# A change to a kernel

A Trainium2 kernel in raw Bass. Each change is traced through the code before it is run; then its result is given, and at the end why.

## The inputs

From the reference program:

~~~python
kernel_name = 'mk_flamingo_gated_d1_seqx_r4_95a286'
~~~

The reference program's inputs, by name, type and shape:

~~~text
x: float32 [8, 512, 256]
ctx_1024: float32 [8, 512, 256]
g_xattn: float32 [1]
g_ffn: float32 [1]
L0_xattn_Wq: float32 [256, 256]
L0_xattn_bq: float32 [256]
L0_xattn_Wk: float32 [256, 256]
L0_xattn_bk: float32 [256]
L0_xattn_Wv: float32 [256, 256]
L0_xattn_bv: float32 [256]
L0_xattn_Wo: float32 [256, 256]
L0_xattn_bo: float32 [256]
L0_ffn_clip_x: float32 [1]
L0_ffn_clip_down: float32 [1]
L0_ffn_w_gate: float32 [704, 256]
L0_ffn_w_up: float32 [704, 256]
L0_ffn_w_down: float32 [256, 704]
~~~

## The kernel

This version passes the check below. Parts that the changes do not touch are left out, as marked.

~~~python
from contextlib import ExitStack
import numpy as np
import concourse.bass as bass
from concourse import mybir
F32 = mybir.dt.float32
BF16 = mybir.dt.bfloat16
I16 = mybir.dt.int16
ALU = mybir.AluOpType
ACT = mybir.ActivationFunctionType
AX = mybir.AxisListType
B, S, D = 8, 512, 256
H, HD = 16, 16
INNER = 704
P = 128
NT = B * S // P
# ... lines 16 to 36 left out
DMA = 16
# ... lines 38 to 53 left out
def build(nc, a, scratch, out_dram):
    top = ExitStack()
    with top:
# ... lines 57 to 60 left out
        def sem(name):
            return top.enter_context(nc.semaphore(name))
        X = sb(top, "X", [P, NT, D])
        V = sb(top, "V", [P, NT, D])
# ... lines 65 to 119 left out
        def x1_rstd(pool, k, hf):
            T = TPB * (B - 2 + k) + 2 * hf
            pool.wait_ge(tail_moments, 2 * k + hf + 1)
            nc.gpsimd.tensor_tensor(spread1[:, k, 2 * hf:2 * hf + 2], moments1[:, k, 2 * hf:2 * hf + 2, 1], ln_const[:, 2, 0:2], ALU.add).then_inc(tail_step, 1)
            pool.wait_ge(tail_step, 2 * k + hf + 1)
            nc.gpsimd.tensor_tensor(rstd[:, T:T + 2], spread1[:, k, 2 * hf:2 * hf + 2], ln_const[:, 3, 0:2], ALU.pow).then_inc(tail_scaled, 1)
        def x1_variance(pool, b):
# ... lines 127 to 130 left out
            nc.gpsimd.tensor_tensor(ln_tmp[1][:], ln_tmp[0][:], ln_const[:, 2, :], ALU.add).then_inc(ln_step, 1)
# ... lines 132 to 143 left out
        NLOAD = 2 * NTERM * DMA
        def load_unit(sp, b, g, which=(0, 1)):
            both = ((k6[g], TERMS_K, 2), (q6[g], TERMS_Q, 0))
            for dst, terms, c0 in (both[w] for w in which):
                for t, n in enumerate(terms):
                    src = scratch[n, c0 + g // 2, (g % 2) * 64:(g % 2) * 64 + 64, bass.ds(b * S, S)]
                    sp.dma_start(dst[t * HD:(t + 1) * HD, :, :], src.rearrange("(h d) t -> d h t", d=HD)).then_inc(unit_in[g], DMA)
# ... lines 151 to 210 left out
        NSTORE = 3 * DMA
        def rope(dve, b, i):
# ... lines 213 to 218 left out
            nc.vector.scalar_tensor_tensor(work[:, i, 0, :], src[:, h, :], bias[:, i:i + 1], cs[:, 0, :], ALU.add, ALU.mult)
            o = i + 1 - 2 * h
            nc.vector.scalar_tensor_tensor(work[:, i, 1, :], src[:, 1 - h, :], bias[:, o:o + 1], cs[:, 1, :], ALU.add, ALU.mult).then_inc(rot_ready, 1)
        def rope_sum(eng, ns, b, i):
            eng.wait_ge(rot_ready, 4 * b + i + 1)
            ns.tensor_tensor(work[:, i, 0, :], work[:, i, 0, :], work[:, i, 1, :], ALU.add if i % 2 else ALU.subtract)\
# ... lines 225 to 249 left out
        def store(sp, b, i):
            sp.wait_ge(mid_ready, 4 * b + i + 1)
            sp.wait_ge(lo_ready, 4 * b + i + 1)
            for n in range(3):
                sp.dma_start(scr_rows[n, 1 - i // 2, i % 2, :, :, bass.ds(b * S, S)], parts[:, i, n, :]).then_inc(stored[i], DMA)
# ... lines 255 to 262 left out
        with nc.Block() as block:
            @block.sync
            def _(sp):
                ctx_v = a["ctxT"].rearrange("(c p) t -> p c t", p=P)
                x_v = a["x"].rearrange("(t p) d -> p t d", p=P)
                def load_x(b, arrived):
                    tiles = bass.ds(TPB * b, TPB)
                    sp.dma_start(X[:, tiles, :], x_v[:, tiles, :]).then_inc(arrived, DMA)
                def load_ctx(b):
                    if b >= 2:
                        sp.wait_ge(v_ready, 2 * (b - 1))
                    sp.dma_start(ctx[b % 2][:], ctx_v[:, :, b * S:(b + 1) * S]).then_inc(ctx_in[b % 2], DMA)
# ... lines 275 to 286 left out
                def load_late(lo, hi):
                    for dst, src in late[lo:hi]:
                        sp.dma_start(dst, src).then_inc(late_in, DMA)
                UNITS = {3: (0, 0), 4: (0, 1), 5: (1, 0), 6: (1, 1)}
                def body(b):
                    for i in range(3):
                        store(sp, b - 1, i)
                    if b + 2 < B:
                        load_ctx(b + 2)
                    store(sp, b - 1, 3)
                    if b > 1:
                        load_late(4 * (b - 2), 4 * (b - 1))
                    if b == 3:
                        for i in range(4):
                            sp.wait_ge(stored[i], NSTORE)
                    if b in UNITS:
                        load_unit(sp, 0, UNITS[b][0], (UNITS[b][1],))
                sp.dma_start(wk[:], a["wkT"].rearrange("(c p) n -> p c n", p=P)).then_inc(k_in, DMA)
                load_ctx(0)
                load_x(0, x0_in)
                sp.dma_start(bias[:], a["bkq"]).then_inc(bias_in, DMA)
                sp.dma_start(cs[:], a["rope"]).then_inc(bias_in, DMA)
                sp.dma_start(wv[:], a["wvT"].rearrange("(c p) n -> p c n", p=P)).then_inc(v_in, DMA)
                sp.dma_start(wq[:], a["wqT"].rearrange("(c p) n -> p c n", p=P)).then_inc(q_in, DMA)
                load_x(1, x1_in)
                sp.dma_start(gates[:], a["gates"].partition_broadcast(P)).then_inc(gate_in, DMA)
# ... lines 313 to 320 left out
            def _(pe):
                def body(pair, odd):
                    b = 2 * pair + odd
                    pe.wait_ge(ctx_in[odd], DMA * (pair + 1))
                    if is_first(b):
                        pe.wait_ge(k_in, DMA)
# ... lines 327 to 342 left out
                    def project_v():
                        if is_first(b):
                            pe.wait_ge(v_in, DMA)
# ... lines 346 to 358 left out
                    if is_first(b):
                        pe.wait_ge(q_in, DMA)
# ... lines 361 to 387 left out
            def _(act):
                def normalise(b):
                    act.wait_ge(shift_ready, b + 1)
                    wait_if(act, xT_ready, KC * b)
                    for t in range(TPB):
                        T = TPB * b + t
                        nc.scalar.activation(xn[:, t, :], X[:, bass.ds(T, 1), :].rearrange("p o d -> p (o d)"), ACT.Identity,
# ... lines 395 to 423 left out
                act.wait_ge(gate_in, DMA)
# ... lines 425 to 429 left out
            def _(dve):
                def statistics(b, ts):
                    if 0 in ts:
                        if b < 3:
                            dve.wait_ge((x0_in, x1_in, x2_in)[b], DMA)
                        else:
                            dve.wait_ge(x_in, DMA * (B - 3))
                        if b >= 2:
                            dve.wait_ge(moments_ready, b - 1)
                    for t in ts:
                        nc.vector.bn_stats(x_stats[:, b % 2, t, :], X[:, TPB * b + t, :]).then_inc(x_stats_ready, 1)
# ... lines 441 to 473 left out
                dve.wait_ge(bias_in, 2 * DMA)
# ... lines 475 to 479 left out
            def _(pool):
                def scale_and_shift(b):
# ... lines 482 to 484 left out
                    nc.gpsimd.tensor_tensor(x_spread[:], moments[:, b % 2, :, 1], ln_const[:, 2, :], ALU.add).then_inc(x_spread_step, 1)
# ... lines 486 to 519 left out
                pool.wait_ge(late_in, 11 * DMA)
# ... lines 521 to 601 left out
        with nc.Block() as block:
            @block.sync
            def _(sp):
                def max_rows(n, g):
                    sp.wait_ge(mrow_ready, n + 1)
                    for i in range(MROWS):
                        sp.dma_start(q6[g][ROWS + i:ROWS + i + 1, :, :].rearrange("o h (t p) -> o (h t) p", p=P),
                                     mrow[g % 2][i * HPU * TPB:(i + 1) * HPU * TPB, :]).then_inc(mrow_in[g], DMA)
                def body(b):
                    for g in range(UPB):
                        u = UPB * b + g
                        nb, ng = (b + 1, g - 1) if g else (b, 3)
                        if not (is_last(b) and g) and not (is_first(b) and g == 0):
                            sp.wait_ge(st_ready, 16 * u)
                            load_unit(sp, nb, ng)
                        if not (is_last(b) and g == 3):
                            max_rows(u + 1, (g + 1) % UPB)
                load_unit(sp, 0, 2)
                for i in range(3):
                    store(sp, B - 1, i)
                max_rows(0, 0)
                store(sp, B - 1, 3)
                load_unit(sp, 0, 3)
                for i in range(4):
                    sp.wait_ge(stored[i], 2 * NSTORE)
                body(0)
                for i in range(4):
                    sp.wait_ge(stored[i], B * NSTORE)
                with sp.Fori(1, B - 1) as b:
# ... lines 631 to 633 left out
            def _(pe):
# ... lines 635 to 708 left out
                def body(b):
                    for g in range(UPB):
                        u = UPB * b + g
                        pe.wait_ge(mrow_in[g], MROWS * DMA * (b + 1))
# ... lines 713 to 754 left out
            def _(act):
# ... lines 756 to 765 left out
                def x1_total(b, t):
                    act.wait_ge(x1_ready, 2 * b + t // 2 + 1)
                    T = bass.ds(TPB * b + t, 1)
                    nc.scalar.activation(unused[t % 2][:], X[:, T, :].rearrange("p o d -> p (o d)"), ACT.Copy, accum_out=x1_sum[:, T]).then_inc(x1_summed, 1)
                def x1_spread(b, t):
                    act.wait_ge(x1_centred, 2 * b + 2)
                    T = bass.ds(TPB * b + t, 1)
                    nc.scalar.activation(unused[t % 2][:], X[:, T, :].rearrange("p o d -> p (o d)"), ACT.Square, bias=negmean1[:, T],
# ... lines 774 to 804 left out
                for t in range(2):
                    T = TPB * (B - 1) + t
                    nc.scalar.activation(V[:, T, :], X[:, T, :], ACT.Identity, bias=shift1[:, t:t + 1], scale=rstd[:, T:T + 1]).then_inc(tail_half, 1)
            @block.vector
            def _(dve):
                def maxima(b, g, h, j, pair):
                    dve.wait_ge(mx_ready, 8 * (UPB * b + g) + 2 * h + j + 1)
                    lo = h * TPB + 2 * j
                    nc.vector.tensor_reduce(negm[g % 2][:, lo:lo + 2], pair[:], op=ALU.max, axis=AX.X, negate=True).then_inc(mx_read, 1)
# ... lines 814 to 828 left out
                def residual(b, hf):
                    dve.wait_ge(wo_ready, 2 * (b - 1) + hf + 1)
                    dve.wait_ge(xb_ready, b)
                    xt = X[:, bass.ds(TPB * (b - 1) + 2 * hf, 2), :]
                    src = project_bank(b, hf)
                    nc.vector.tensor_tensor(xt, src.rearrange("p (t d) -> p t d", t=2), xt, ALU.add).then_inc(x1_ready, 1)
                def x1_statistics(b, ts):
                    dve.wait_ge(x1_ready, 2 * b + ts[0] // 2 + 1)
                    for t in ts:
                        nc.vector.bn_stats(stats[:, b - (B - 2), t, :], X[:, TPB * b + t, :]).then_inc(tail_stats, 1)
# ... lines 839 to 844 left out
                def x1_normalise(b, hf):
                    k = b - (B - 2)
                    dve.wait_ge(tail_scaled, 2 * k + hf + 1)
                    for t in (2 * hf, 2 * hf + 1):
                        T = TPB * b + t
                        nc.vector.tensor_scalar(V[:, T, :], X[:, T, :], moments1[:, k, t, 0:1], rstd[:, T:T + 1], ALU.subtract, ALU.mult).then_inc(xn_done, 1)
# ... lines 851 to 856 left out
                def body(b):
                    for g in range(UPB):
                        for kt in range(TPB):
# ... lines 860 to 863 left out
                            if kt == 2 and g in (1, 2) and not is_first(b):
                                residual(b, g - 1)
# ... lines 866 to 898 left out
                def weight_maxima(n):
                    if n == 0:
                        dve.wait_ge(late_in, 11 * DMA)
                    if n < NIC:
                        rows = slice(2 * n, 2 * n + 2)
                        nc.vector.tensor_reduce(wmax[:, rows], wf[:, rows, :], op=ALU.max, axis=AX.X, apply_absolute_value=True).then_inc(w_step, 1)
                    elif n < NIC + KC:
                        i = n - NIC
                        nc.vector.tensor_reduce(wmax[:, WD + i:WD + i + 1], wd[:, i, 0:INNER], op=ALU.max, axis=AX.X,
                                                apply_absolute_value=True).then_inc(w_step, 1)
                    elif n == NIC + KC:
# ... lines 910 to 914 left out
                        nc.vector.tensor_scalar(clips[:], clipe[:], 1.0, QMAX, ALU.add, ALU.mult).then_inc(clip_step, 1)
# ... lines 916 to 943 left out
                residual(B, 0)
                x1_statistics(B - 1, (0, 1))
                residual(B, 1)
# ... lines 947 to 958 left out
            def _(pool):
# ... lines 960 to 994 left out
                def prepare_weights(g):
                    if g == 0:
                        pool.wait_ge(w_step, WJOBS)
                    if g < 2:
                        for i in range(NIC * g, NIC * (g + 1)):
                            nc.gpsimd.tensor_scalar(wf[:, i, :], wf[:, i, :], winv[:, i:i + 1], MAGIC, ALU.mult, ALU.add)
                    if g == 2:
                        for c in range(KC):
                            nc.gpsimd.tensor_tensor(diag[:, c, :], ident[:], wscale[:, WD + c:WD + c + 1].broadcast_to([P, P]), ALU.mult).then_inc(diag_ready, 1)
                        for c in range(KC):
                            last = nc.gpsimd.tensor_scalar(wd[:, c, :], wd[:, c, :], winv[:, WD + c:WD + c + 1], MAGIC, ALU.mult, ALU.add)
                        last.then_inc(w_step, 1)
                    if g == 3:
                        pool.wait_ge(w_step, WJOBS + 1)
                        nc.gpsimd.tensor_scalar(wfq[:], wf[:], -MAGIC, 1.0, ALU.add, ALU.mult).then_inc(w_int, 1)
                def body(b):
                    for g in range(UPB):
                        if not (is_last(b) and g == 3):
                            nb, ng = (b, g + 1) if g < 3 else (b + 1, 0)
                            split_max(nb, ng)
                            unit_values(nb, ng)
                        if not (is_first(b) and g == 0):
                            normalise(b, g)
                        if isinstance(b, int) and b == 1 and g == 0:
                            nc.gpsimd.tensor_tensor(woT[:], wo_raw[:], tanhg[:, 0:1].unsqueeze(2).broadcast_to([P, KC, D]), ALU.mult).then_inc(woT_ready, 1)
                        if g == 0 and beyond_second(b):
                            x1_variance(pool, b - 2)
                            x1_normalise(b - 2)
                        if g == 3 and not is_first(b) and not is_last(b):
                            x1_means(pool, b - 1)
                        if isinstance(b, int) and b == 2:
                            prepare_weights(g)
                        if g == 2:
                            for t in range(TPB):
                                xt = X[:, bass.ds(TPB * b + t, 1), :].rearrange("p o d -> p (o d)")
                                last = nc.gpsimd.tensor_tensor(xt, xt, bo_b[:], ALU.add)
                            last.then_inc(xb_ready, 1)
                def x1_normalise(b):
                    pool.wait_ge(x1_scaled, b + 1)
                    tiles = bass.ds(TPB * b, TPB)
                    m, s = (v[:, tiles].unsqueeze(2).broadcast_to([P, TPB, D]) for v in (mean, rstd))
                    nc.gpsimd.tensor_tensor(V[:, tiles, :], X[:, tiles, :], m, ALU.subtract).then_inc(xn_step, 1)
                    pool.wait_ge(xn_step, b + 1)
                    nc.gpsimd.tensor_tensor(V[:, tiles, :], V[:, tiles, :], s, ALU.mult).then_inc(xn_done, TPB)
                pool.wait_ge(v_blank, 4)
                unit_values(0, 0)
                split_max(0, 0)
                pool.wait_ge(wobv_kept, 1)
                nc.gpsimd.tensor_tensor(bo_b[:], bo_b[:], bo_raw[:], ALU.add).then_inc(bo_ready, 1)
                pool.wait_ge(bo_ready, 1)
                pool.wait_ge(tanh_ready, 1)
                nc.gpsimd.tensor_tensor(bo_b[:], bo_b[:], tanhg[:, 0:1].broadcast_to([P, D]), ALU.mult).then_inc(bo_ready, 1)
                pool.wait_ge(bo_ready, 2)
                body(0)
                body(1)
                body(2)
                with pool.Fori(3, B - 1) as b:
                    body(b)
                body(B - 1)
                for hf in range(2):
                    x1_rstd(pool, 0, hf)
                normalise(B, 0)
                for hf in range(2):
                    x1_rstd(pool, 1, hf)
        psB.close()
        psAB.close()
        stB.close()
        mid.close()
        SLOT = [(0, c) for c in range(NI)] + [(None, NI)] + [(1, c) for c in range(NI)]
        GROUPS = [(s, min(s + 2, SLOTS)) for s in range(0, SLOTS, 2)]
        NG = len(GROUPS)
        BY_POOL = (0, 2, 4, 6, 8, 9)
        NPOOL = len(BY_POOL)
        NDVE = SLOTS - NPOOL
        hmax = sb(top, "hmax", [P, PAIRS * NG])
        amax = sb(top, "amax", [P, 2])
        gmax = sb(top, "gmax", [P, 2])
        ascale = sb(top, "ascale", [P, 2])
        ainv = sb(top, "ainv", [P, 2])
        gscale = sb(top, "gscale", [P, 2 * NIC])
        hst = sb(top, "hst", [P, PAIRS * SLOTS, 512])
        stC = ExitStack()
        GR, UR, UBR, HR = 3, 4, 3, 3
        wf_flat = wf[:].rearrange("p r n -> p (r n)")
        wfq_flat = wfq[:].rearrange("p r n -> p (r n)")
        v_flat = V[:].rearrange("p t d -> p (t d)")
        hq_even = sb(stC, "hq_even", [P, SLOTS, 512], BF16)
        sil = [wf_flat[:, 512 * i:512 * (i + 1)] for i in range(UR)]
        xi = [wf_flat[:, 2048 + 512 * i:2048 + 512 * (i + 1)].bitcast(I16).rearrange("p (t d) -> p t d", t=4) for i in range(2)]
        xq = [wf_flat[:, 3072 + 512 * i:3072 + 512 * (i + 1)].bitcast(BF16).rearrange("p (t d) -> p t d", t=4) for i in range(2)]
        xqT = [wfq_flat[:, 1024 * i:1024 * (i + 1)].rearrange("p (c t) -> p c t", c=KC) for i in range(2)]
        upb = [hq_even[:, 2 * i:2 * i + 2, :].rearrange("p s n -> p (s n)").bitcast(F32) for i in range(UBR)]
# ... lines 1087 to 1093 stand in the diff
        u_ps = [banks[:, GR + i, :] for i in range(UR)]
        xqT_ps = banks[:, 7, :].bitcast(BF16).rearrange("p (c t) -> p c t", c=KC)
        xqT0_ps = [banks[:, 7 - c, 0:256].bitcast(BF16) for c in range(KC)]
        spread_ps = banks[:, 7, 0:P]
        y_ps = [banks[:, 2 * i:2 * i + 2, :].rearrange("p o (t d) -> p (o t) d", d=D) for i in range(YR)]
        amax_ready = sem("amax_ready")
        spread_ready = sem("spread_ready")
        gmax_ready = sem("gmax_ready")
        ascale_step = sem("ascale_step")
        ascale_ready = sem("ascale_ready")
        xs_ready = sem("xs_ready")
        xs0_ready = [sem(f"xs0_ready{k}") for k in range(2)]
        xq_ready = sem("xq_ready")
        xqT_ready = sem("xqT_ready")
        xq0_ready = sem("xq0_ready")
        xqT0_ready = sem("xqT0_ready")
        xqT0_kept = sem("xqT0_kept")
        xqT_kept = [sem(f"xqT_kept{k}") for k in range(2)]
        gscale_ready = sem("gscale_ready")
        gu_ready = sem("gu_ready")
        sil_ready = sem("sil_ready")
        upb_ready = sem("upb_ready")
        hg_ready = sem("hg_ready")
        hv_ready = sem("hv_ready")
        hmax_ready = sem("hmax_ready")
        dscale_ready = sem("dscale_ready")
        hs_ready = sem("hs_ready")
        hs_first = sem("hs_first")
        hq_ready = sem("hq_ready")
        y_ready = sem("y_ready")
# ... lines 1124 to 1129 stand in the diff
            return (p, s - ring) if s >= ring else (p - 1, max(t for t in range(per_pair) if t % ring == s))
        def wait_product(eng, p, s):
            if s in BY_POOL:
                eng.wait_ge(hg_ready, NPOOL * p + BY_POOL.index(s) + 1)
            else:
                eng.wait_ge(hv_ready, NDVE * p + sum(t not in BY_POOL for t in range(s + 1)))
        def group_of(s):
            return next(j for j, (lo, hi_) in enumerate(GROUPS) if s < hi_)
        def no_slot(p):
            return isinstance(p, int) and p < 0
        def is_start(p):
            return isinstance(p, int) and p == 0
        def over_pairs(eng, body):
            body(0)
            with eng.Fori(1, PAIRS - 1) as p:
                body(p)
            body(PAIRS - 1)
        def last_pair(p):
            return isinstance(p, int) and p == PAIRS - 1
        with nc.Block() as block:
            @block.tensor
            def _(pe):
                def spread(n):
                    pe.wait_ge(amax_ready, n + 1)
                    nc.tensor.transpose(spread_ps, amax[:, n:n + 1].broadcast_to([P, P]), ident[:]).then_inc(spread_ready, 1)
                def transpose_first():
                    for j in range(2):
                        pe.wait_ge(xq0_ready, j + 1)
                        for kc in range(KC):
                            for t in (2 * j, 2 * j + 1):
                                last = nc.tensor.transpose(xqT0_ps[kc][:, t * P:(t + 1) * P], xq[0][:, t, kc * P:(kc + 1) * P], identb[:])
                            if j == 1:
                                last.then_inc(xqT0_ready, 1)
                def transpose_chunk(p, k):
                    n = 2 * p + k
                    pe.wait_ge(xq_ready, n)
                    if k == 0:
                        wait_if(pe, xqT_kept[1], p)
                    elif is_start(p):
                        pe.wait_ge(xqT0_kept, 2)
                    else:
                        pe.wait_ge(xqT_kept[0], p)
                    for kc in range(KC):
                        for t in range(4):
                            last = nc.tensor.transpose(xqT_ps[:, kc, t * P:(t + 1) * P], xq[k][:, t, kc * P:(kc + 1) * P], identb[:])
                    last.then_inc(xqT_ready, 1)
                def body(p):
                    for s, (ck, c) in enumerate(SLOT):
                        if s == 0:
                            if is_start(p):
                                pe.wait_ge(xqT0_kept, 2)
                            else:
                                pe.wait_ge(xqT_kept[0], p)
                        if s == NI:
                            pe.wait_ge(xqT_kept[1], p + 1)
                        gp, gs = ring_user(p, s, GR)
                        if not no_slot(gp):
                            pe.wait_ge(sil_ready, SLOTS * gp + gs + 1)
                        up, us = ring_user(p, s, UR)
                        if not no_slot(up):
                            if us in BY_POOL:
                                pe.wait_ge(upb_ready, NPOOL * up + BY_POOL.index(us) + 1)
                            else:
                                wait_product(pe, up, us)
                        for dst, w in ((g_ps[s % GR], wgT), (u_ps[s % UR], wuT)):
                            if ck is None:
                                for k in range(2):
                                    lo = NI * P + k * REST
                                    for kc in range(KC):
                                        last = nc.tensor.matmul(dst[k * REST:(k + 1) * REST, :], w[:, kc, lo:lo + REST], xqT[k][:, kc, :],
                                                                start=(kc == 0), stop=(kc == KC - 1))
                            else:
                                for kc in range(KC):
                                    last = nc.tensor.matmul(dst, w[:, kc, c * P:(c + 1) * P], xqT[ck][:, kc, :],
                                                            start=(kc == 0), stop=(kc == KC - 1))
                        last.then_inc(gu_ready, 1)
                        if s == 1:
                            transpose_chunk(p, 1)
                        if s == 7 and not last_pair(p):
                            transpose_chunk(p + 1, 0)
                def down(n):
                    p, k = n // 2, n % 2
                    if n >= YR:
                        pe.wait_ge(y1_ready, n - YR + 1)
                    order = [(s, s - k * (NI + 1)) for s in range(k * (NI + 1), k * (NI + 1) + NI)]
                    order.insert(0 if k else NI, (NI, NI))
                    for i, (s, c) in enumerate(order):
                        pe.wait_ge(hq_ready, NG * p + group_of(s) + 1)
                        lo, hi_ = (k * REST, (k + 1) * REST) if c == NI else (0, P)
                        for t in range(4):
                            mm = nc.tensor.matmul(y_ps[n % YR][:, t, :], hq[p % 2][lo:hi_, s, t * P:(t + 1) * P], wdT[lo:hi_, c, :],
# ... lines 1221 to 1231 left out
                for n in range(NCH):
# ... lines 1233 to 1254 left out
                    lo, hi_ = GROUPS[m % NG]
                    s0 = SLOTS * (m // NG)
                    if m >= HR:
                        act.wait_ge(hq_ready, m - HR + 1)
                    nc.scalar.activation(hi[m % HR][:, 0:hi_ - lo, :], hst[:, s0 + lo:s0 + hi_, :], ACT.Copy, scale=ainv[:, 1:2]).then_inc(hs_ready, 1)
                act.wait_ge(ascale_ready, 1)
                nc.scalar.activation(xi[0][:, 2:4, :], V[:, 2:4, :], ACT.Copy, scale=ainv[:, 0:1]).then_inc(xs0_ready[1], 1)
                nc.scalar.activation(xi[1], V[:, 4:8, :], ACT.Copy, scale=ainv[:, 0:1]).then_inc(xs_ready, 1)
                act.wait_ge(xqT0_ready, 1)
                nc.scalar.activation(xqT[0][:, 0, :], xqT0_ps[0], ACT.Copy).then_inc(xqT0_kept, 1)
                act.wait_ge(gscale_ready, 1)
                over_pairs(act, body)
                act.wait_ge(ascale_ready, 2)
                for m in range(PAIRS * NG):
                    if m != 1:
                        scale_h(m)
            @block.vector
            def _(dve):
                def scales(n):
                    dve.wait_ge(spread_ready, n + 1)
                    nc.vector.tensor_reduce(gmax[:, n:n + 1], spread_ps, op=ALU.max, axis=AX.X).then_inc(gmax_ready, 1)
                    dve.wait_ge(gmax_ready, n + 1)
                    nc.vector.tensor_scalar(ascale[:, n:n + 1], gmax[:, n:n + 1], clips[:, n:n + 1], None, ALU.mult).then_inc(ascale_step, 1)
                    dve.wait_ge(ascale_step, n + 1)
                    nc.vector.reciprocal(ainv[:, n:n + 1], ascale[:, n:n + 1]).then_inc(ascale_ready, 1)
                def scale_x(p, k):
                    nc.vector.tensor_scalar(xi[k], V[:, bass.ds(8 * p + 4 * k, 4), :], ainv[:, 0:1], None, ALU.mult).then_inc(xs_ready, 1)
                def clip_x(p, k):
                    n = 2 * p + k
                    dve.wait_ge(xs_ready, n)
                    if not is_start(p):
                        dve.wait_ge(xqT_ready, 2 * p - 1)
                    nc.vector.tensor_scalar(xq[k], xi[k], QMAX, -QMAX - 1.0, ALU.min, ALU.max).then_inc(xq_ready, 1)
                def keep_chunk(p):
                    dve.wait_ge(xqT_ready, 2 * p + 1)
                    nc.vector.tensor_copy(xqT[1], xqT_ps).then_inc(xqT_kept[1], 1)
                def largest(p, j):
                    lo, hi_ = GROUPS[j]
                    for s in range(lo, hi_):
                        wait_product(dve, p, s)
                    nc.vector.tensor_reduce(hmax[:, bass.ds(NG * p + j, 1)], hst[:, bass.ds(SLOTS * p + lo, hi_ - lo), :], op=ALU.max, axis=AX.XY,
                                            apply_absolute_value=True).then_inc(hmax_ready, 1)
                LARGEST = {1: (1, 4), 2: (1, 5), 3: (0, 0), 5: (0, 1), 7: (0, 2), 9: (0, 3)}
                def largest_of(col, lo, hi_):
                    for s in range(lo, hi_):
                        wait_product(dve, PAIRS - 1, s)
                    nc.vector.tensor_reduce(hmax[:, NG * PAIRS - 2 + col:NG * PAIRS - 1 + col], hst[:, SLOTS * (PAIRS - 1) + lo:SLOTS * (PAIRS - 1) + hi_, :],
                                            op=ALU.max, axis=AX.XY, apply_absolute_value=True).then_inc(hmax_ready, 1)
                def body(p):
                    for s, (ck, c) in enumerate(SLOT):
                        if s == SLOTS - 1 and last_pair(p):
                            largest_of(0, SLOTS - 3, SLOTS - 2)
                        if s not in BY_POOL:
                            n = SLOTS * p + s
                            dve.wait_ge(sil_ready, n + 1)
                            nc.vector.scalar_tensor_tensor(hst[:, bass.ds(n, 1), :].rearrange("p o t -> p (o t)"), u_ps[s % UR],
                                                           gscale[:, NIC + c:NIC + c + 1], sil[s % UR], ALU.mult, ALU.mult).then_inc(hv_ready, 1)
                        if s in LARGEST:
                            back, j = LARGEST[s]
                            if not no_slot(p - back):
                                largest(p - back, j)
                        if s == 2:
                            keep_chunk(p)
                        if s == SLOTS - 1 and last_pair(p):
                            largest_of(1, SLOTS - 2, SLOTS)
                        if not last_pair(p):
                            if s in (2, 6):
                                scale_x(p + 1, s // 4)
                            if s in (3, 7):
                                clip_x(p + 1, s // 4)
                def clip_h(m):
                    lo, hi_ = GROUPS[m % NG]
                    p = m // NG
                    if m == 1:
                        dve.wait_ge(hs_first, 1)
                    else:
                        dve.wait_ge(hs_ready, m + (m == 0))
                    if p >= 2:
                        dve.wait_ge(y_ready, 2 * (2 * (p - 2) + (1 if hi_ <= NI else 2)))
                    nc.vector.tensor_scalar(hq[p % 2][:, lo:hi_, :], hi[m % HR][:, 0:hi_ - lo, :], QMAX, -QMAX - 1.0, ALU.min, ALU.max)\
# ... lines 1335 to 1346 stand in the diff
                nc.vector.tensor_scalar(xi[0][:, 0:2, :], V[:, 0:2, :], ainv[:, 0:1], None, ALU.mult).then_inc(xs0_ready[0], 1)
                nc.vector.tensor_scalar(gscale[:], wscale[:, 0:2 * NIC], ascale[:, 0:1], None, ALU.mult).then_inc(gscale_ready, 1)
                for j in range(2):
                    dve.wait_ge(xs0_ready[j], 1)
                    nc.vector.tensor_scalar(xq[0][:, 2 * j:2 * j + 2, :], xi[0][:, 2 * j:2 * j + 2, :], QMAX, -QMAX - 1.0, ALU.min, ALU.max).then_inc(xq0_ready, 1)
                dve.wait_ge(xqT0_ready, 2)
                nc.vector.tensor_copy(xqT[0][:, 1, :], xqT0_ps[1]).then_inc(xqT0_kept, 1)
                clip_x(0, 1)
                over_pairs(dve, body)
                dve.wait_ge(hmax_ready, PAIRS * NG)
                nc.vector.tensor_reduce(amax[:, 1:2], hmax[:], op=ALU.max, axis=AX.X).then_inc(amax_ready, 1)
                scales(1)
                dve.wait_ge(ascale_ready, 2)
                nc.vector.tensor_scalar(hi[1], hst[:, 2:4, :], ainv[:, 1:2], None, ALU.mult).then_inc(hs_first, 1)
                nc.vector.tensor_scalar(dscale[:], dscale[:], ascale[:, 1:2], None, ALU.mult).then_inc(dscale_ready, 1)
                for n in range(NCH):
                    for j in range(GPC):
                        clip_h(GPC * n + j)
                        if n and j == (n > 1):
# ... lines 1366 to 1373 stand in the diff
                    residual(NCH - 1, 2 * i, 2 * i + 2, NCH + i)
            @block.gpsimd
            def _(pool):
                for p in range(PAIRS):
                    for j, s in enumerate(BY_POOL):
# ... lines 1379 to 1384 stand in the diff
                def send(t0, t1, ready):
# ... lines 1386 to 1395 stand in the diff
    return np.asarray(w).reshape(H, 2, HD // 2, *np.shape(w)[1:]).swapaxes(0, 1).reshape(np.shape(w))
def paired(w):
    return w.reshape(KC, 2, HPU, HD, *w.shape[1:]).swapaxes(1, 2).reshape(w.shape)
def rope_table():
    inv = (np.float32(1.0) / np.power(np.float32(10000.0), np.arange(0, HD, 2, dtype=np.float32) / np.float32(HD))).astype(np.float32)
    freq = inv[:, None] * np.arange(S, dtype=np.float32)[None, :]
    both = np.stack([np.cos(freq), np.sin(freq)], axis=1).astype(np.float32)
    return np.tile(both, (H, 1, 1))
def kernel(x, ctx_1024, g_xattn, g_ffn, L0_xattn_Wq, L0_xattn_bq, L0_xattn_Wk, L0_xattn_bk, L0_xattn_Wv, L0_xattn_bv,
           L0_xattn_Wo, L0_xattn_bo, L0_ffn_clip_x, L0_ffn_clip_down, L0_ffn_w_gate, L0_ffn_w_up, L0_ffn_w_down):
    import concourse.bacc as bacc
    from concourse.bass_utils import run_bass_kernel_spmd
    flat = {
        "x": np.asarray(x).reshape(B * S, D), "ctxT": np.asarray(ctx_1024).reshape(B * S, D).T,
        "gates": np.concatenate([np.asarray(v) for v in (g_xattn, g_ffn, L0_ffn_clip_x, L0_ffn_clip_down)]),
        "wqT": halves(L0_xattn_Wq).T, "wkT": halves(L0_xattn_Wk).T, "wvT": np.asarray(L0_xattn_Wv).T,
        "woT": paired(np.asarray(L0_xattn_Wo).T), "bkq": np.concatenate([halves(L0_xattn_bk), halves(L0_xattn_bq)]).reshape(4, P).T,
        "bv_col": paired(np.asarray(L0_xattn_bv)).reshape(KC, P).T, "bo": L0_xattn_bo,
        "w_gate": L0_ffn_w_gate, "w_up": L0_ffn_w_up, "w_down": L0_ffn_w_down, "rope": rope_table(),
    }
    nc = bacc.Bacc("TRN2", target_bir_lowering=False, num_devices=1)
    arrays, aps = {}, {}
    for name, value in flat.items():
        value = np.ascontiguousarray(value)
        arrays[f"in_{name}"] = value
        aps[name] = nc.dram_tensor(f"in_{name}", value.shape, mybir.dt.from_np(value.dtype), kind="ExternalInput").ap()
    scratch = nc.dram_tensor("qk_parts", (3, 4, P, B * S), BF16, kind="Internal").ap()
    out = nc.dram_tensor("out", (B * S, D), F32, kind="ExternalOutput").ap()
    build(nc, aps, scratch, out)
    r = run_bass_kernel_spmd(nc, [arrays], core_ids=[0])
    return r.results[0]["out"].reshape(B, S, D)
~~~

## The check

Each version is built for the chip and then run in the instruction-level simulator with its race detector on. The run must end, and the outputs must be finite and agree with the reference within bounds. A version can fail by a data race, a semaphore race, a deadlock, NaN or inf, wrong values, a read of memory that it has not written, or a refusal by the build. The simulator fills memory that was never written with NaN and refuses most reads of bytes that still belong to an earlier tile. The race detector takes semaphore waits and drains, with what follows from them, as order. Queue order serves between TensorE's matmuls and transposes, except in the row-tile case below; on another engine it does not order a compute instruction's write after an earlier compute instruction's read, whatever the distance. It also counts as data races, when nothing orders them, two engines on one PSUM bank and 32-partition quadrant, reads included; two matmuls from different row tiles of one tiling mode into one bank and quadrant; and two Pool instructions in which different Q7 cores both read or both write the same 16 partitions, the cores being counted from each operand's start partition. A wait on an engine's compute instruction covers its earlier compute instructions. Most reads of SBUF or PSUM bytes last written under another tensor's name are refused, padding included.

## Change 1, to the kernel above

~~~diff
--- before.py
+++ after.py
@@ -1087,7 +1087,8 @@
         hi = [wf_flat[:, 512 * i:512 * (i + 1)].bitcast(I16).rearrange("p (s n) -> p s n", n=512) for i in range(HR)]
         hq = [hq_even[:], v_flat[:, 0:SLOTS * 256].bitcast(BF16).rearrange("p (s n) -> p s n", n=512)]
         YR = 4
-        y1 = [v_flat[:, 4096 + 1024 * i:4096 + 1024 * (i + 1)].rearrange("p (t d) -> p t d", t=4) for i in range(2)]
+        YB = 4
+        y1 = [v_flat[:, 4096 + 1024 * i:4096 + 1024 * (i + 1)].rearrange("p (t d) -> p t d", t=4) for i in range(YB)]
         psC = ExitStack()
         banks = ps(psC, "banks", [P, 8, 512])
         g_ps = [banks[:, i, :] for i in range(GR)]
@@ -1124,6 +1125,8 @@
         y1_ready = sem("y1_ready")
         out_ready = sem("out_ready")
         out_done = sem("out_done")
+        x1_out = sem("x1_out")
+        added = [sem(f"added{i}") for i in range(YB)]
         NCH = 2 * PAIRS
         GPC = NG // 2
         def ring_user(p, s, ring, per_pair=SLOTS):
@@ -1335,12 +1338,14 @@
                         .then_inc(hq_ready, 1)
                 def scale_out(n, t0, t1):
                     dve.wait_ge(y_ready, 2 * n + t1 // 2)
-                    nc.vector.tensor_tensor(y1[n % 2][:, t0:t1, :], y_ps[n % YR][:, t0:t1, :],
+                    if n >= YB:
+                        dve.wait_ge(added[n % YB], DMA * (n // YB))
+                    nc.vector.tensor_tensor(y1[n % YB][:, t0:t1, :], y_ps[n % YR][:, t0:t1, :],
                                             dscale[:].unsqueeze(1).broadcast_to([P, t1 - t0, D]), ALU.mult).then_inc(y1_ready, 1)
                 def residual(n, t0, t1, done):
                     dve.wait_ge(y1_ready, done)
                     x = X[:, 4 * n + t0:4 * n + t1, :]
-                    nc.vector.tensor_tensor(x, y1[n % 2][:, t0:t1, :], x, ALU.add).then_inc(out_ready, 1)
+                    nc.vector.tensor_tensor(x, y1[n % YB][:, t0:t1, :], x, ALU.add).then_inc(out_ready, 1)
                 nc.vector.tensor_reduce(amax[:, 0:1], xmax[:], op=ALU.max, axis=AX.X).then_inc(amax_ready, 1)
                 scales(0)
                 dve.wait_ge(ascale_ready, 1)
@@ -1366,8 +1371,6 @@
                             if n == 1:
                                 dve.wait_ge(dscale_ready, 1)
                             scale_out(n - 1, 0, 4)
-                    if n:
-                        residual(n - 1, 0, 4, n)
                 for i in range(2):
                     scale_out(NCH - 1, 2 * i, 2 * i + 2)
                 for i in range(2):
@@ -1379,6 +1382,13 @@
                         pool.wait_ge(upb_ready, NPOOL * p + j + 1)
                         nc.gpsimd.tensor_tensor(hst[:, bass.ds(SLOTS * p + s, 1), :].rearrange("p o t -> p (o t)"), upb[j % UBR], sil[s % UR],
                                                 ALU.mult).then_inc(hg_ready, 1)
+                out_v = out_dram.rearrange("(t p) d -> p t d", p=P)
+                pool.wait_ge(x1_out, DMA * (NCH - 1))
+                for n in range(NCH - 1):
+                    pool.wait_ge(y1_ready, n + 1)
+                    pool.dma_start(out_v[:, 4 * n:4 * n + 4, :], y1[n % YB], accum_op=ALU.add).then_inc(added[n % YB], DMA)
+                for i in range(YB):
+                    pool.wait_ge(added[i], DMA * len(range(i, NCH - 1, YB)))
             @block.sync
             def _(sp):
                 out_v = out_dram.rearrange("(t p) d -> p t d", p=P)
@@ -1386,10 +1396,10 @@
                     sp.wait_ge(out_ready, ready)
                     sp.dma_start(out_v[:, t0:t1, :], X[:, t0:t1, :]).then_inc(out_done, DMA)
                 for n in range(NCH - 1):
-                    send(4 * n, 4 * n + 4, n + 1)
+                    sp.dma_start(out_v[:, 4 * n:4 * n + 4, :], X[:, 4 * n:4 * n + 4, :]).then_inc(x1_out, DMA)
                 for i in range(2):
-                    send(4 * (NCH - 1) + 2 * i, 4 * (NCH - 1) + 2 * i + 2, NCH + i)
-                sp.wait_ge(out_done, (NCH + 1) * DMA)
+                    send(4 * (NCH - 1) + 2 * i, 4 * (NCH - 1) + 2 * i + 2, i + 1)
+                sp.wait_ge(out_done, 2 * DMA)
         psC.close()
         stC.close()
 def halves(w):
~~~

### Trace

1. The diff, hunk by hunk.
 - Hunk 1: `YB = 4`; `y1` grows from 2 to 4 views of `v_flat`, 1024 fp32 each, from column 4096.
 - Hunk 2: new semaphores `x1_out` and `added[0..3]`.
 - Hunk 3: `scale_out` indexes `y1[n % YB]` and waits on `added[n % YB]` for n >= 4; `residual` uses `y1[n % YB]`.
 - Hunk 4: the in-loop `residual(n - 1, 0, 4, n)` goes.
 - Hunk 5: Pool waits for `x1_out`, then issues seven accumulating DMAs `y1` -> `out_v`, then waits for `added`.
 - Hunk 6: sync sends `X` chunks 0..6 without a wait on `out_ready`; the last two sends wait for 1 and 2; the final wait is `2 * DMA`.

2. Sizes. NT = 8*512/128 = 32, so `V` is [P, 32, 256] and `v_flat` has 8192 columns. `y1[3]` spans 7168 to 8192 and ends exactly at the edge. INNER = 704 gives five full chunks of 128 and 64 left over, so NI = 5, SLOTS = 11, GROUPS 6, GPC 3. The pair count follows from V tiles `8 * p + 4 * k`: 32 tiles make PAIRS = 4 and NCH = 8. `hq[1]` takes columns 0:2816, clear of 4096. No SBUF is added.

3. Do the new slots `y1[2]`, `y1[3]` (V tiles 24..31) overwrite live V data? Those tiles are read by `scale_x(3, 0)` and `scale_x(3, 1)` on Vector, incrementing `xs_ready`. The count is 1 from ACT's `xi[1]`, then 2, 3 for p=1, 4, 5 for p=2, and 6, 7 for p=3. `clip_x(3, 0)` waits for 6 and `clip_x(3, 1)` for 7 on Vector, before any `scale_out`. The write after read is therefore ordered by a semaphore, not merely by queue order. The ACT readers of V touch tiles 2..7 only. All views carry V's name, so the written-name check is met.

4. Ring of `y1` by hand.
 - n=0..3: no wait, slots 0..3 are fresh.
 - n=4: `dve.wait_ge(added[0], 16)`. Pool's DMA 0 brings 16. DMA 4 on the same semaphore requires `y1_ready` >= 5, which only follows `scale_out(4)`, so it cannot contribute early. The skill page on DMA warns that two in-flight DMAs on one semaphore fill each other's counts; here they are never in flight together.
 - n=5, 6: the same with `added[1]`, `added[2]`.
 - n=7: `added[3]` >= 16*(7//4) = 16, supplied by DMA 3. Both halves wait for it. Pool never sends chunk 7.
 The slot is thus released only after the DMA has landed, which includes its read of SBUF. The earlier write by Vector to the same slot is covered through Pool's wait on `y1_ready`.

5. `y1_ready` values. `scale_out(n - 1, 0, 4)` runs at n=1 (j=0) and n=2..7 (j=1), giving 1..7. The two last halves give 8 and 9. Pool waits for n+1, 1..7, each met by exactly the increment for its chunk, all from one engine in order. `residual(NCH - 1, 2 * i, 2 * i + 2, NCH + i)` waits for 8 and 9. PE's `down(n)` waits for n-3 (n=4: 1, n=7: 4), unchanged.

6. What goes with the removed residual? It held a wait on `y1_ready` >= n, read `y1`, wrote `X` and incremented `out_ready`. Did a later Vector write rest on that wait? `clip_h` writes `hq`, guarded by `y_ready` for p >= 2, and reads `hi` behind `hs_ready` or `hs_first`. PE's reuse of `y_ps` uses its own `y1_ready` wait. The only buffer relying on residual's order was the `y1` ring, now behind `added`. `out_ready` now takes 1 and 2 from the last two residuals; `send(..., i + 1)` matches. `out_done` receives two DMAs, 32, matching `2 * DMA`.

7. Is `X` final when sync reads it at once? The new sends carry no wait. Chunks 0..6 are X tiles 0..27, holding x plus the attention output, from `residual(b, hf)` in the second block and Pool's `bo_b` addition behind `xb_ready`. Those are in the previous `nc.Block()`, and `psB.close()` stands between the blocks. Order would have to come from the end of the block. The Vector writes at the tail are followed by `x1_statistics`, which waits on `x1_ready`, so they are complete on Vector before the block ends; ACT also waits on `x1_ready` for earlier batches. The crossing from Vector to sync depends on the join of all engines at the block end. The Trainium skill does not say how a block ends. The printed layout reuses freed memory after blocks under the plain assumption of a join, so the suspicion remains a small residue.

8. Does anything write X tiles 0..27 in the third block? The printed writers of X there are only `residual(NCH - 1, ...)` with tiles 28..31. They are disjoint from the seven sends, so no race. The last sends read 28:30 and 30:32 after `out_ready` 1 and 2.

9. DRAM order. Accumulate reads and rewrites its destination, and the skill page on DMA requires waiting for any earlier DMA on those bytes. Pool waits for `x1_out` >= 16*7 = 112, the full total of all seven copies, so partial counts cannot satisfy it. The seven accumulates hit disjoint chunks, and none touches chunk 7. Each destination element is named once.

10. Legality. Accumulation in a DMA is SWDGE only and this one is issued from Pool; both sides are fp32, no cast; neither side is PSUM. Source is [P, 4, 256], destination [P, 4, 256]; the SBUF side keeps partitions in dim 0 and its later dims stay inside one row. Runs are 1 KiB, 512 runs per DMA, 32 per engine, 224 over the seven, far from filling the rings. The build's semaphore budget comes out of the 256 on the core, of which some are reserved; five are added, and the total lies partly in left-out lines, so it cannot be formed.

11. Can it hang? Sync's seven sends wait for nothing. Pool first finishes its products, which Vector needs before the down phase anyway. Vector at `scale_out(4)` needs `added[0]`, hence DMA 0, hence `x1_out` and `y1_ready` 1, both already reachable. PE at `down(7)` needs `y1_ready` 4, before Vector's first `added` wait. No cycle closes. Pool's final waits are 2, 2, 2, 1 times 16 (n=0,4; 1,5; 2,6; 3), which equal what is issued.

12. Values. Chunks 0..6 give x1 + y1 added in fp32, as the old `tensor_tensor` did; the last chunk keeps the Vector path. `dscale` includes the gate as before, since `scale_out` is otherwise unchanged.

13. Weighing. The riskiest new access is the accumulating DMA on `out_v`, closed by `pool.wait_ge(x1_out, DMA * (NCH - 1))`; the slot reuse is closed by `dve.wait_ge(added[n % YB], DMA * (n // YB))`. What remains is the unguarded read of `X` across the block boundary and the unseen semaphore total. Neither shows a fault in the printed lines, so the forecast is that the version passes.

Verdict before the run: it passes the check (chance of passing: 87 in 100).

### Result

The version passed the check. It also gave the right result on a Trainium2 chip.

## Why change 1 passed

A near version deadlocked:

~~~text
DeadlockException: Deadlock detected!
simulate(): machine quiescent with 5 timeline(s) still parked — deadlock:
  The program has branches, so an instruction said to be still to come may never run.
  Core 0: SP is stuck at I-7632 (UnconditionalBranch, just after kernel.py:1397): out_done (Sem217) is 32 and must be >= 144. Everything found on this core that adds to it has run; SP I-7626 (DMACopy, kernel.py:1397) is the last in program order.
  Core 0: PL is stuck at I-7642 (EventSemaphore): barrier_Pool_Activation_PE_DVE_SP_gather (Sem96) is 3 and must be >= 4. SP I-7639 (Drain, just after kernel.py:1397) would add 1, but comes 1 instruction after I-7632, where SP is stuck.
[cut]
~~~

From that version to this one:

~~~diff
--- before.py
+++ after.py
@@ -1400,5 +1400,5 @@
                 for i in range(2):
                     send(4 * (NCH - 1) + 2 * i, 4 * (NCH - 1) + 2 * i + 2, i + 1)
-                sp.wait_ge(out_done, (NCH + 1) * DMA)
+                sp.wait_ge(out_done, 2 * DMA)
         psC.close()
         stC.close()
~~~

The easiest place to break is the split of the output path. Chunks 0..6 now reach `out_dram` by a plain copy and then an accumulating DMA, while only the two halves of chunk 7 still use `send`. The accumulate reads its destination and writes it later, so the copy must have landed first. `pool.wait_ge(x1_out, DMA * (NCH - 1))` asks for 112, the full total of seven copies. That an earlier DMA's semaphore must be waited for is a rule of the Trainium skill's DMA page.

`y1` is reused only after `dve.wait_ge(added[n % YB], DMA * (n // YB))`. Each `added` semaphore has one DMA in flight at a time, since the next needs a later `y1_ready`.

The seven copies now increment `x1_out`, so `out_done` gets 2 increments, 32 in all. The final line `sp.wait_ge(out_done, 2 * DMA)` matches. The near version kept `(NCH + 1) * DMA`, which is 144: the message reports `out_done` at 32 with every contributor run, and SP never reaches its Drain. Pool therefore stands at the block's gather barrier, 3 of 4. The rule there is plain arithmetic on the code: a wait must not exceed what is issued.

A version without the `x1_out` or `added` waits is not run.

The trace in hindsight. The forecast was right. Step 6 decided the case the near version shows: `out_done` receives two DMAs, 32, against a wait for `2 * DMA`. Steps 4, 5, 9 and 11 close the other risks, and their recounts hold: 16 for `added[0..3]` at n = 4..7, `y1_ready` 1..7 then 8 and 9, 112 for `x1_out`, and final waits of 32, 32, 32 and 16. Step 7 left the block boundary as a guess about a join; the near message shows a gather barrier naming all five engines, with an SP Drain feeding it, and the pass settles it for the simulator. Step 10's semaphore budget rested on left-out lines; the build accepted it. Step 12's remark on the gate in `dscale` also rested on left-out lines.

To carry over. When a change moves some DMAs from one completion semaphore to another, recount every wait on both, the final one included, and check that an accumulating DMA waits for the full total of the copies into its destination.
